# A change to a kernel

A Trainium2 kernel in raw Bass. Each change is traced through the code before it is run; then its result is given, and at the end why.

## The inputs

The reference program's inputs, by name, type and shape:

~~~text
x: float32 [32, 64, 512]
ctx_4096: float32 [32, 64, 512]
mask_1x1xSxS2_ff0: float32 [1, 1, 64, 64]
g_xattn: float32 [1]
g_ffn: float32 [1]
L0_xattn_Wq: float32 [4096, 512]
L0_xattn_Wk: float32 [1024, 512]
L0_xattn_Wv: float32 [1024, 512]
L0_xattn_Wo: float32 [512, 4096]
L0_xattn_q_norm_w: float32 [128]
L0_xattn_k_norm_w: float32 [128]
L0_ffn_gate_w: float32 [16, 512]
L0_ffn_w_gate_up: float32 [16, 256, 512]
L0_ffn_w_down: float32 [16, 512, 128]
L0_ffn_shared_w_gate_up: float32 [1024, 512]
L0_ffn_shared_w_down: float32 [512, 512]
~~~

## The kernel

This version passes the check below. Parts that the changes do not touch are left out, as marked.

~~~python
from contextlib import ExitStack
import numpy as np
import concourse.bass as bass
from concourse import mybir
F32 = mybir.dt.float32
F32R = mybir.dt.float32r
BF16 = mybir.dt.bfloat16
I32 = mybir.dt.int32
U32 = mybir.dt.uint32
ALU = mybir.AluOpType
ACT = mybir.ActivationFunctionType
AX = mybir.AxisListType.X
P = 128
B, S, D = 32, 64, 512
T = B * S
KD = D // P
H, KVH, HD = 32, 8, 128
HG = H // KVH
NT = T // P
CT = 2 * P
NC = T // CT
CB = CT // S
STEPS = KVH * NC
E, EI = 16, 128
SI = 512
NB = (2 * T + E * (P - 1)) // P
PAIRS = (NB - 3) // 2
EPS = 1e-5
LN2_GROUPS = ((0, 8), (8, 14), (14, 16))
KV_PIECES = ((0, 1024), (1024, 2048), (2048, 4096), (4096, 6144), (6144, 8192))
def build(nc, x, ctxT, wk, wv, w_att, w_shd, mask, g_x, g_f, q_w, k_w, gate, w_gu, w_dn, out):
    kbuf = nc.dram_tensor("kbuf", [STEPS, P, CT], F32, kind="Internal").ap()
    vbuf = nc.dram_tensor("vbuf", [STEPS, P, CT], F32, kind="Internal").ap()
    h2buf = nc.dram_tensor("h2buf", [T, D], F32, kind="Internal").ap()
    ybuf = nc.dram_tensor("ybuf", [NB * P, D], F32, kind="Internal").ap()
    slotbuf = nc.dram_tensor("slotbuf", [NB * P, 1], I32, kind="Internal").ap()
# ... lines 37 to 40 left out
    with ExitStack() as ctx:
        def sb(name, shape, dt=F32, stack=ctx):
            return stack.enter_context(nc.sbuf_tensor(name, shape, dt))
        def sem(name):
            return ctx.enter_context(nc.semaphore(name))
# ... lines 46 to 66 left out
        with ExitStack() as a:
            W = [[sb(f"w{p}{'hl'[q]}", [P, 4096], F32R, a) for q in range(2)] for p in range(2)]
# ... lines 69 to 92 left out
            ve1 = sb("ve1", [P, 1], F32, a)
            rs1 = sb("rs1", [P, 1], F32, a)
        with ExitStack() as a:
            qs = sb("qs", [P, 2, CB, 2, S], F32, a)
            sq = sb("sq", [P, 2, CB, 2, S], F32, a)
            pb = sb("pb", [P, 8, S], F32, a)
            sqb = sb("sqb", [P, 3, 2, CB, 2, S], BF16, a)
            pt = [sb(f"pt{'hl'[q]}", [P, 2, HG * S], F32R, a) for q in range(2)]
            ah = sb("ah", [P, 2, HG, 2, S], F32R, a)
            al = sb("al", [P, 2, HG, 2, S], F32R, a)
            kt = sb("kt", [P, CB, S], F32, a)
            vt = sb("vt", [P, 2, HD], F32, a)
            wraw = sb("wraw", [P, 512], F32, a)
            vhl = [sb(f"vt{'hl'[q]}", [P, 2, HD], F32R, a) for q in range(2)]
            onec = sb("onec", [P, 1], BF16, a)
            qv = sb("qv", [P, 8], F32, a)
            qr = sb("qr", [P, 8], F32, a)
            mx = sb("mx", [P, 8], F32, a)
            sm = sb("sm", [P, 8], F32, a)
            rc = sb("rc", [P, 8], F32, a)
        with ExitStack() as a:
            h2 = [sb(f"h2{q}", [P, D], F32, a) for q in range(4)]
            draw = sb("draw", [P, 4 * D], F32, a)
# ... lines 116 to 152 left out
        PS = [ctx.enter_context(nc.psum_tensor(f"ps{q}", [P, 512], F32)) for q in range(8)]
# ... lines 154 to 164 left out
        w0_in, w_hi, w_lo, acc_zero = sem("w0_in"), sem("w_hi"), sem("w_lo"), sem("acc_zero")
        wr_in, kt_in, vt_in = sem("wr_in"), sem("kt_in"), sem("vt_in")
        q_done, q_copy, q_sq, ss_done, q_var, q_rt = (
            sem("q_done"), sem("q_copy"), sem("q_sq"), sem("ss_done"), sem("q_var"), sem("q_rt"))
        s_done, s_scaled, s_masked, s_max, s_sub, s_exp, s_sum, s_rcp, p_ready = (
            sem("s_done"), sem("s_scaled"), sem("s_masked"), sem("s_max"), sem("s_sub"), sem("s_exp"),
            sem("s_sum"), sem("s_rcp"), sem("p_ready"))
        sq_pool, sq_b1, sq_r, sq_b2, sq_b3, v_split, pT_hi = (
            sem("sq_pool"), sem("sq_b1"), sem("sq_r"), sem("sq_b2"), sem("sq_b3"), sem("v_split"), sem("pT_hi"))
        pT_done, pT_evac, pv_done, a_hi, a_lo, o_done, acc_done = (
            sem("pT_done"), sem("pT_evac"), sem("pv_done"), sem("a_hi"), sem("a_lo"), sem("o_done"),
            sem("acc_done"))
        x3_in, x1_done, st_done, mv_done, var3, rt3, nb_ok, h2_done, h2_act, h2_stored, h2T_done, h2T_hi, h2T_lo = (
            [sem("x3_in0"), sem("x3_in1")], sem("x1_done"), sem("st_done"), sem("mv_done"), sem("var3"), sem("rt3"),
            sem("nb_ok"), sem("h2_done"), sem("h2_act"), [sem(f"h2_stored{q}") for q in range(4)], sem("h2T_done"), sem("h2T_hi"), sem("h2T_lo"))
        shd_in, shd_hi, shd_lo = sem("shd_in"), sem("shd_hi"), sem("shd_lo")
# ... lines 181 to 198 left out
        dve_mark, pool_mark = sem("dve_mark"), sem("pool_mark")
        block = ctx.enter_context(nc.Block())
        @block.sync
        def _(sp):
# ... lines 203 to 240 left out
            sp.dma_start(graw[:], gate).then_inc(g_in, 16)
            def next_loads(i, x_tiles=None):
                sp.wait_ge(s_done, i + 1)
                sp.dma_start(kt[:].rearrange("p b t -> p (b t)"), kbuf[i + 1]).then_inc(kt_in, 16)
                sp.wait_ge(v_split, 2 * i + 2)
                sp.dma_start(vt[:].rearrange("p b t -> p (b t)"), vbuf[i + 1]).then_inc(vt_in, 16)
                if x_tiles is not None:
                    x_tiles()
                sp.wait_ge(w_hi, i + 8)
                sp.wait_ge(w_lo, i + 8)
                sp.dma_start(wraw[:], w_att[i + NC]).then_inc(wr_in, 16)
# ... lines 252 to 258 left out
                def x_tiles():
                    for q in range(2):
                        sp.wait_ge(x1_done, 2 * t + 1 + q)
                        sp.dma_start(xt3[q][:], x[2 * t + 2 + q]).then_inc(x3_in[q], 16)
# ... lines 263 to 287 left out
            def load_gate_up(c, done=wgu_in):
                sp.wait_ge(gu_done, 8 * c + 8)
                sp.dma_start(wgu[:, bass.ds(4 * c, 4), :],
                             w_gu[bass.ds(4 * c, 4)].rearrange("e p n -> p e n")).then_inc(done, 16)
# ... lines 292 to 296 left out
            def store_block(b, q):
                sp.wait_ge(ye_ok, b + 3)
                sp.dma_start(y_t[b], ye[q][:]).then_inc(y_st[q], 16)
# ... lines 300 to 310 left out
        def _(pool):
# ... lines 312 to 324 left out
            pool.iota(iota_e[:], pattern=[[1, E]], base=0, channel_multiplier=0,
                      allow_small_or_imprecise_dtypes=True).then_inc(pool_const, 1)
            pool.iota(iota_b[:], pattern=[[1, NB]], base=0, channel_multiplier=0,
                      allow_small_or_imprecise_dtypes=True).then_inc(pool_const, 1)
            pool.iota(tok[:], pattern=[[P, NT]], base=0, channel_multiplier=1).then_inc(pool_const, 1)
            pool.wait_ge(pool_const, 10)
# ... lines 331 to 334 left out
                pool.tensor_tensor(kr[:], kv_[:], mhalf[:, 0:KVH], ALU.pow).then_inc(k_rt, 1)
            pool.wait_ge(kvw_lo, len(KV_PIECES))
            pool.memset(accf[:, 4096:8192], 0.0).then_inc(acc_zero, 1)
            pool.wait_ge(hT_lo, NT)
            pool.wait_ge(v_stored, 16 * NT + 16)
            pool.wait_ge(k_stored, 16 * NT + 16)
            pool.memset(onec[:], 1.0).then_inc(acc_zero, 1)
            for t in (ah, al):
                pool.memset(t[:, 1].rearrange("p h b s -> p (h b s)").bitcast(F32), 0.0).then_inc(acc_zero, 1)
            def split_squares(j):
                flat = lambda t: t.rearrange("p b h s -> p (b h s)")
                part = [flat(sqb[:, z, 0]) for z in range(3)]
                pool.wait_ge(q_sq, 2 * j + 1)
                pool.wait_ge(sq_b1, 2 * j + 1)
                pool.tensor_tensor(flat(sq[:, 0]), flat(sq[:, 0]), part[0], ALU.subtract).then_inc(sq_pool, 1)
                pool.wait_ge(sq_pool, 3 * j + 1)
                pool.sem_inc(pool_mark, 1)
                pool.tensor_copy(part[1], flat(sq[:, 0])).then_inc(sq_pool, 1)
                pool.wait_ge(sq_pool, 3 * j + 2)
                pool.tensor_tensor(part[2], flat(sq[:, 0]), part[1], ALU.subtract).then_inc(sq_pool, 1)
            def inverse_root(j):
                pool.wait_ge(q_var, j + 1)
                pool.tensor_tensor(qr[:], qv[:], mhalf[:, 0:8], ALU.pow).then_inc(q_rt, 1)
            def split_v(j):
                pool.wait_ge(vt_in, 16 * j + 16)
                pool.wait_ge(pv_done, 2 * j + 2)
                pool.sem_inc(pool_mark, 1)
                pool.tensor_copy(vhl[0][:], vt[:]).then_inc(v_split, 1)
                pool.wait_ge(v_split, 2 * j + 1)
                pool.tensor_tensor(vhl[1][:], vt[:], vhl[0][:], ALU.subtract).then_inc(v_split, 1)
            split_squares(0)
            inverse_root(0)
            split_v(0)
            pool.wait_ge(w_hi, 8)
            pool.wait_ge(w_lo, 8)
            pool.memset(accf[:, 0:4096], 0.0).then_inc(acc_zero, 1)
            with pool.Fori(1, STEPS) as j:
                split_squares(j)
                inverse_root(j)
                split_v(j)
            for z, (n0, n1) in enumerate(LN2_GROUPS):
                pool.wait_ge(var3, z + 1)
                pool.tensor_tensor(rs3[:, n0:n1], ve3[:, n0:n1], mhalf[:, 0:n1 - n0], ALU.pow).then_inc(rt3, 1)
            pool.wait_ge(shd_hi, 1)
            pool.wait_ge(o_done, 2 * STEPS + 1)
            pool.tensor_tensor(W[1][0][:, 2048:4096], draw[:], W[1][0][:, 0:2048], ALU.subtract).then_inc(shd_lo, 1)
            pool.wait_ge(slot_ok, 1)
            pool.wait_ge(zero_st, 16)
            for s in range(2):
                for n in range(NT):
                    pool.indirect_dma_start(slotbuf, bass.IndirectOffsetOnAxis(sli[:, s, n:n + 1], 0),
                                            tok[:, n:n + 1], None).then_inc(scat, 16)
            pool.wait_ge(sidx_ok, 1)
            for q in range(4):
                pool.wait_ge(h2_stored[q], 16 * (NT // 4) + 16)
            def gather_block(b, q):
                pool.wait_ge(xgT_done, b + 1)
                pool.tensor_copy(icur[q][:], sidx[:, bass.ds(b, 1)]).then_inc(ic_ok, 1)
                pool.wait_ge(ic_ok, b + 1)
                pool.sem_inc(pool_mark, 1)
                pool.indirect_dma_start(xg[q][:], None, h2buf,
                                        bass.IndirectOffsetOnAxis(icur[q][:, 0:1], 0)).then_inc(xg_in[q], 16)
# ... lines 397 to 408 left out
        def group_of(n):
            return 1 + sum(n >= n1 for n0, n1 in LN2_GROUPS)
        def h2_ready(n):
            if n < 4:
                return h2_done, n + 1
            return (h2_done, 5 + (n - 5) // 2) if n % 2 else (h2_act, 1 + (n - 4) // 2)
        def pv_view(bp, b2):
            return PS[4 + b2][:, bp * 256:(bp + 1) * 256].rearrange("p (h s) -> p h s", s=S)
        def split_product(pe, dst, l_hi, l_lo, r_hi, r_lo, first, last):
            pe.matmul(dst, l_hi, r_lo, start=first, stop=False)
            pe.matmul(dst, l_lo, r_hi, start=False, stop=False)
            return pe.matmul(dst, l_hi, r_hi, start=False, stop=last)
        @block.tensor
        def _(pe):
# ... lines 423 to 426 left out
            def kv_half(j, cp, tt):
                for k in range(KD):
                    if j == 0 and k % 2 == 0:
                        pe.wait_ge(kvw_lo, k // 2 + 1)
                    w = slice((j % 2) * 2048 + k * 512, (j % 2) * 2048 + (k + 1) * 512)
                    ts = slice(tt * P, (tt + 1) * P)
                    mm = split_product(pe, PS[j][:], c_hi[cp][:, k, ts], c_lo[cp][:, k, ts],
                                       W[j // 2][0][:, w], W[j // 2][1][:, w], k == 0, k == KD - 1)
                return mm
# ... lines 436 to 462 left out
            def q_head(hp, h, chunk, w):
                for k in range(KD):
                    c0 = k * 512 + (2 * hp + h) * P
                    hc = [hT[:, bass.ds(chunk, 1), x_, k, :].rearrange("p a t -> p (a t)") for x_ in range(2)]
                    mm = split_product(pe, PS[hp][:, h * CT:(h + 1) * CT], w[0][:, c0:c0 + P],
                                       w[1][:, c0:c0 + P], hc[0], hc[1], k == 0, k == KD - 1)
                return mm
            def scores(j):
                pe.wait_ge(q_copy, 2 * j + 2)
                pe.wait_ge(kt_in, 16 * j + 16)
                for hp in range(2):
                    for b in range(CB):
                        for h in range(2):
                            mm = pe.matmul(PS[3][h * S:(h + 1) * S, (CB * hp + b) * S:(CB * hp + b + 1) * S],
                                           qs[:, hp, b, h], kt[:, b, :], start=True, stop=True)
                mm.then_inc(s_done, 1)
            def q_sums(j):
                pe.wait_ge(sq_pool, 3 * j + 3)
                pe.wait_ge(sq_b1, 2 * j + 2)
                pe.wait_ge(sq_b2, j + 1)
                pe.wait_ge(sq_b3, j + 1)
                for hp in range(2):
                    for b in range(CB):
                        for z in range(3):
                            mm = pe.matmul(PS[2][:, CB * hp + b:CB * hp + b + 1],
                                           sqb[:, z, hp, b].rearrange("p h s -> p (h s)"), onec[:],
                                           start=(z == 0), stop=(z == 2))
                mm.then_inc(ss_done, 1)
            def project_out(bp, w_o, heads):
                for h in heads:
                    c0 = 2048 + h * 512
                    lh, ll = (t[:, bp, h].rearrange("p b s -> p (b s)") for t in (ah, al))
                    mm = split_product(pe, PS[6 + bp][:], lh, ll, w_o[0][:, c0:c0 + 512],
                                       w_o[1][:, c0:c0 + 512], h == 0, h == HG - 1)
                if heads[-1] == HG - 1:
                    mm.then_inc(o_done, 1)
            def transpose_probs(i):
                for m in range(4):
                    if m % 2 == 0:
                        pe.wait_ge(p_ready, 2 * i + 1 + m // 2)
                    src = pb[:, CB * (m // 2) + 2 * (m % 2):CB * (m // 2) + 2 * (m % 2) + 2, :]
                    mm = pe.transpose(PS[2 + m % 2][:, m // 2 * P:(m // 2 + 1) * P], src.rearrange("p b s -> p (b s)"), ident[:])
                mm.then_inc(pT_done, 1)
            def probs_v(i):
                pe.wait_ge(v_split, 2 * i + 2)
                pe.wait_ge(a_hi, 4 * i + 4)
                pe.wait_ge(a_lo, 4 * i + 4)
                for bp in range(2):
                    pe.wait_ge(pT_hi, 2 * i + 1 + bp)
                    pe.wait_ge(pT_evac, 2 * i + 1 + bp)
                    for z, (v_part, p_part) in enumerate(((0, 1), (1, 0), (0, 0))):
                        for b2 in range(2):
                            rows = slice(b2 * S, (b2 + 1) * S)
                            mm = pe.matmul(PS[4 + b2][:, bp * 256:(bp + 1) * 256], vhl[v_part][rows, bp, :],
                                           pt[p_part][rows, bp, :], start=(z == 0), stop=(z == 2))
                            if bp == 1 and z == 2:
                                mm.then_inc(pv_done, 1)
            def step(i, chunk_q, w_q, w_o, w_before, q_ready, o_ready):
                if q_ready is not None:
                    pe.wait_ge(w_lo, q_ready)
                pe.wait_ge(sq_b1, 2 * i + 1)
                q_head(0, 0, chunk_q, w_q)
                q_head(0, 1, chunk_q, w_q).then_inc(q_done, 1)
                pe.wait_ge(sq_b1, 2 * i + 2)
                q_head(1, 0, chunk_q, w_q)
                transpose_probs(i)
                q_head(1, 1, chunk_q, w_q).then_inc(q_done, 1)
                probs_v(i)
                scores(i + 1)
                pe.wait_ge(acc_done, 2 * i + 1)
                project_out(1, w_before, (0, 1, 2))
                q_sums(i + 1)
                project_out(1, w_before, (3,))
                pe.wait_ge(w_lo, o_ready)
                pe.wait_ge(a_hi, 4 * i + 6)
                pe.wait_ge(a_lo, 4 * i + 6)
                pe.wait_ge(acc_done, 2 * i + 2)
                project_out(0, w_o, (0, 1, 2, 3))
            pe.wait_ge(w_lo, 4)
# ... lines 542 to 544 left out
            scores(0)
            pe.wait_ge(acc_zero, 4)
            q_sums(0)
            def group(i0, p, last=False):
                step(i0, 1, W[p], W[p], W[1 - p], None, i0 + 8)
                with pe.Fori(0, NC - 2) as t:
                    step(i0 + 1 + t, t + 2, W[p], W[p], W[p], None, i0 + 8)
                if not last:
                    step(i0 + NC - 1, 0, W[1 - p], W[p], W[p], i0 + 12, i0 + 8)
# ... lines 554 to 573 left out
            def transpose_h2(n):
                pe.wait_ge(*h2_ready(n))
                if n >= 4:
                    pe.wait_ge(h2T_lo, n - 3)
                for k in range(KD):
                    mm = pe.transpose(PS[n % 4][:, k * P:(k + 1) * P], h2[n % 4][:, k * P:(k + 1) * P], ident[:])
                mm.then_inc(h2T_done, 1)
# ... lines 581 to 595 left out
            def gate_up(c, it, halves=(0, 1)):
                if halves[0] == 0:
                    pe.wait_ge(act_f, 4 * c + it + 1)
                for u in halves:
                    for k in range(KD):
                        c0 = k * 2 * SI + u * SI + it * P
                        mm = split_product(pe, PS[2 * (it % 2) + u][:], W[0][0][:, c0:c0 + P],
                                           W[0][1][:, c0:c0 + P], hT[:, bass.ds(2 * c, 2), 0, k, :],
                                           hT[:, bass.ds(2 * c, 2), 1, k, :], k == 0, k == KD - 1)
                    mm.then_inc(gu_done, 1)
            def down(c, it):
                pe.wait_ge(act_lo, 4 * c + it + 1)
                for tl in range(4):
                    if it == 0:
                        pe.wait_ge(sh_done, 4 * c + tl + 1)
                    c0 = it * 512
                    mm = split_product(pe, PS[4 + tl][:], W[1][1][:, c0 + tl * P:c0 + (tl + 1) * P],
                                       W[1][1][:, 2048 + c0 + tl * P:2048 + c0 + (tl + 1) * P],
                                       W[1][0][:, c0:c0 + 512], W[1][0][:, 2048 + c0:2048 + c0 + 512],
                                       it == 0, it == 3)
                    if it == 3:
                        mm.then_inc(dn_done, 1)
            def shared(c):
                for it in range(3):
                    gate_up(c, it)
                down(c, 0)
                gate_up(c, 3)
                for it in range(1, 4):
                    down(c, it)
# ... lines 625 to 656 left out
            def expert_T(b, q):
                pe.wait_ge(xg_in[q], 8 * (b - q) + 16)
                for k in range(KD):
                    mm = pe.transpose(PS[q][:, k * P:(k + 1) * P], xg[q][:, k * P:(k + 1) * P], ident[:])
                mm.then_inc(xgT_done, 1)
            def expert_gate_up(b, q, e, ks):
                for k in ks:
                    mm = pe.matmul(PS[2 + q][:, 0:2 * EI], xgT[q][:, k, :],
                                   wgu[:, bass.ds(e, 1), k * 2 * EI:(k + 1) * 2 * EI].rearrange("p a n -> p (a n)"),
                                   start=(k == 0), stop=(k == KD - 1))
                if ks[-1] == KD - 1:
                    mm.then_inc(eg_done, 1)
            def expert_of(b, early=False):
                e = pe.value_load(ebi[0:1, bass.ds(b, 1)], min_val=0, max_val=E - 1)
                if early:
                    return e, pe.value_load(ebw[0:1, bass.ds(b, 1)], min_val=16, max_val=32)
                return e
            def expert_down(b, q):
                e = expert_of(b)
                pe.wait_ge(eT_evac, b + 1)
                pe.wait_ge(ye_ok, b + 1)
                pe.matmul(PS[5 + q][:], acteT[:], wdn[:, bass.ds(e, 1), :].rearrange("p a n -> p (a n)"),
                          start=True, stop=True).then_inc(ed_done, 1)
# ... lines 680 to 722 left out
        def _(act):
# ... lines 724 to 726 left out
            act.wait_ge(ctx_in, 16)
            act.copy(c_hi[0][:], craw[:]).then_inc(ctx_hi, 1)
            for z, (c0, c1) in enumerate(KV_PIECES):
                act.wait_ge(kvw_in[z], 16)
                act.copy(W[c0 // 4096][0][:, c0 % 4096:c0 % 4096 + c1 - c0], accf[:, c0:c1]).then_inc(kvw_hi, 1)
            act.wait_ge(setup_in, 96)
            act.activation(tg[:], gcol[:], ACT.Tanh).then_inc(const_act, 1)
            act.wait_ge(const_dve, 1)
            def split_first(slices):
                for z in slices:
                    act.copy(W[0][0][:, z * 512:(z + 1) * 512], accf[:, z * 512:(z + 1) * 512]).then_inc(w_hi, 1)
            def kv_tile(c, n, cp, tt, n_last=False):
                if tt == 1:
                    act.wait_ge(ctx_in, 16 * c + 32)
                    act.copy(c_hi[1 - cp][:], craw[:]).then_inc(ctx_hi, 1)
                for j in range(2):
                    act.wait_ge(k_done, 2 * n + 1 + j)
                    act.activation(ksq[:, j].rearrange("p g d -> p (g d)"), PS[j][:],
                                   ACT.Square).then_inc(k_sq, 1)
                if n_last:
                    act.wait_ge(w0_in, 16)
                    act.wait_ge(k_done, 2 * NT)
                    split_first(range(0, 4))
                act.wait_ge(v_stored, 16 * n + 16)
                for j in range(2):
                    act.wait_ge(v_done, 2 * n + 1 + j)
                    act.copy(vo[:, j * 512:(j + 1) * 512], PS[2 + j][:]).then_inc(v_evac, 1)
                act.wait_ge(hT_done, n + 1)
                act.copy(hT[:, bass.ds(c, 1), 0, :, tt * P:(tt + 1) * P].rearrange("p a k t -> p (a k) t"),
                         PS[6][:].rearrange("p (k t) -> p k t", k=KD)).then_inc(hT_hi, 1)
                act.wait_ge(k_stored, 16 * n + 16)
                for j in range(2):
                    act.wait_ge(kT_done, 2 * n + 1 + j)
                    act.activation(ko[:, 4 * j:4 * j + 4, :].rearrange("p g t -> p (g t)"), PS[4 + j][:],
                                   ACT.Copy, scale=wqk[:, 0:1]).then_inc(kT_evac, 1)
# ... lines 762 to 771 left out
            def q_out(hp, j):
                act.wait_ge(q_done, 2 * j + 1 + hp)
                act.copy(qs[:, hp], q_view(hp)).then_inc(q_copy, 1)
            def squares(hp, j):
                act.wait_ge(ss_done, j + 1)
                act.activation(sq[:, hp], q_view(hp), ACT.Square).then_inc(q_sq, 1)
                act.activation(sqb[:, 0, hp], q_view(hp), ACT.Square).then_inc(sq_b1, 1)
            def squares_2(j):
                act.wait_ge(sq_r, j + 1)
                act.copy(sqb[:, 1, 1], sq[:, 1]).then_inc(sq_b2, 1)
            def exps(j):
                for hp in range(2):
                    act.wait_ge(s_sub, 2 * j + 1 + hp)
                    act.activation(pb[:, CB * hp:CB * hp + CB, :], pb[:, CB * hp:CB * hp + CB, :], ACT.Exp).then_inc(
                        s_exp, 1)
            for hp in range(2):
                q_out(hp, 0)
                squares(hp, 0)
            squares_2(0)
            split_first(range(4, 8))
            exps(0)
            def probs_hi(i):
                act.wait_ge(pT_done, i + 1)
                for bp in range(2):
                    act.copy(pt[0][:, bp, :], PS[2 + bp][:, 0:HG * S]).then_inc(pT_hi, 1)
            def a_hi_tile(i, bp):
                if bp == 1:
                    act.wait_ge(o_done, 2 * i + 1)
                    act.wait_ge(a_lo, 4 * i + 6)
                for b2 in range(2):
                    act.wait_ge(pv_done, 2 * i + 3 + b2)
                    act.copy(ah[:, bp, :, b2, :], pv_view(bp, b2)).then_inc(a_hi, 1)
            def split_slice(i, w, sl):
                act.wait_ge(wr_in, 16 * i + 16)
                act.copy(w[0][:, bass.ds(sl * 512, 512)] if not isinstance(sl, int) else
                         w[0][:, sl * 512:(sl + 1) * 512], wraw[:]).then_inc(w_hi, 1)
            def act_step(i, w, sl):
                act.wait_ge(s_done, i + 1)
                q_out(0, i + 1)
                squares(0, i + 1)
                probs_hi(i)
                q_out(1, i + 1)
                squares(1, i + 1)
                a_hi_tile(i, 0)
                squares_2(i + 1)
                a_hi_tile(i, 1)
                split_slice(i, w, sl)
                exps(i + 1)
            with act.Fori(0, KVH // 2 - 1) as gg:
                for p in range(2):
                    i0 = 2 * NC * gg + NC * p
# ... lines 823 to 825 left out
            act.wait_ge(const_dve, 2)
            act.copy(g_hl[:, :, 0:E], graw[:].rearrange("p (k e) -> p k e", k=KD)).then_inc(g_hi_ok, 1)
            for p in range(2):
                i0 = STEPS - 2 * NC + NC * p
# ... lines 830 to 835 left out
            act.wait_ge(shd_in, 16)
            act.copy(W[1][0][:, 0:2048], draw[:]).then_inc(shd_hi, 1)
            for n in range(NT):
                act.wait_ge(h2T_done, n + 1)
# ... lines 840 to 847 left out
            for c in range(4):
                act.wait_ge(lg_done, c + 1)
                act.copy(lgT[:, c * 512:(c + 1) * 512], PS[4 + c][0:E, :]).then_inc(lg_evac, 1)
                act.copy(lgT2[:, c * 512:(c + 1) * 512], PS[4 + c][2 * E:3 * E, :]).then_inc(lg_evac, 1)
            def xT_out(b, q):
                act.wait_ge(xgT_done, b + 3)
                act.copy(xgT[q][:].rearrange("p k t -> p (k t)"), PS[q][:]).then_inc(xgT_evac, 1)
            def silu_split(c, first=False):
                for it in range(4):
# ... lines 857 to 865 left out
                    act.wait_ge(act_f, 4 * c + it + 3)
                    act.copy(W[1][1][:, it * 512:(it + 1) * 512], aft[0][:]).then_inc(act_hi, 1)
            silu_split(0, first=True)
            with act.Fori(1, 3) as c:
                silu_split(c)
            silu_split(3)
            def silu(b, q):
                act.wait_ge(eg_done, b + 1)
                act.activation(sge[:], PS[2 + q][:, 0:EI], ACT.Silu).then_inc(e_sil, 1)
            xT_out(1, 1)
            silu(0, 0)
            def act_block(b, q):
                if not isinstance(b, int) or b + 2 < NB:
                    act.wait_ge(eg_done, b + 1)
                    xT_out(b + 2, q)
                act.wait_ge(e_act, b + 1)
                silu(b + 1, 1 - q)
# ... lines 883 to 888 left out
        def _(dve):
# ... lines 890 to 895 left out
            dve.wait_ge(ctx_hi, 1)
            dve.tensor_tensor(c_lo[0][:], craw[:], c_hi[0][:], ALU.subtract).then_inc(ctx_lo, 1)
            for z, (c0, c1) in enumerate(KV_PIECES):
                dve.wait_ge(kvw_hi, z + 1)
                cs = slice(c0 % 4096, c0 % 4096 + c1 - c0)
                dve.tensor_tensor(W[c0 // 4096][1][:, cs], accf[:, c0:c1], W[c0 // 4096][0][:, cs],
                                  ALU.subtract).then_inc(kvw_lo, 1)
            dve.wait_ge(setup_in, 96)
            dve.tensor_tensor(wqk[:], qkw[:, 0:1], qkw[:, 1:2], ALU.mult).then_inc(const_dve, 1)
            def rest_first(slices):
                for z in slices:
                    dve.wait_ge(w_hi, z + 1)
                    cs = slice(z * 512, (z + 1) * 512)
                    dve.tensor_tensor(W[0][1][:, cs], accf[:, cs], W[0][0][:, cs], ALU.subtract).then_inc(w_lo, 1)
            def kv_tile(c, n, cp, tt, n_last=False):
                dve.wait_ge(x_in, 16 * n + 16)
                dve.bn_stats(st1[:], xt[tt][:]).then_inc(ln_st, 1)
                dve.wait_ge(ln_st, n + 1)
                dve.sem_inc(dve_mark, 1)
                dve.bn_aggr(mv1[:], st1[:]).then_inc(ln_mv, 1)
                dve.wait_ge(ln_mv, n + 1)
                dve.tensor_scalar(ve1[:], mv1[:, 1:2], EPS, None, ALU.add).then_inc(ln_var, 1)
                if tt == 1:
                    dve.wait_ge(ctx_hi, c + 2)
                    dve.tensor_tensor(c_lo[1 - cp][:], craw[:], c_hi[1 - cp][:],
                                      ALU.subtract).then_inc(ctx_lo, 1)
                dve.wait_ge(ln_rt, n + 1)
                dve.tensor_scalar(h1[:], xt[tt][:], mv1[:, 0:1], rs1[:, 0:1], ALU.subtract,
                                  ALU.mult).then_inc(h_done, 1)
                dve.wait_ge(k_sq, 2 * n + 2)
                dve.tensor_reduce(kss[:], ksq[:].rearrange("p j g d -> p (j g) d"), AX,
                                  ALU.add).then_inc(k_ss, 1)
                dve.wait_ge(k_ss, n + 1)
                dve.tensor_scalar(kv_[:], kss[:], 1.0 / HD, EPS, ALU.mult, ALU.add).then_inc(k_var, 1)
                dve.wait_ge(k_rt, n + 1)
                for j in range(2):
                    dve.tensor_tensor(kn[:, 4 * j:4 * j + 4, :],
                                      PS[j][:].rearrange("p (g d) -> p g d", d=HD),
                                      kr[:, 4 * j:4 * j + 4].unsqueeze(2).to_broadcast([P, 4, HD]),
                                      ALU.mult).then_inc(kn_done, 1)
                if n_last:
                    rest_first(range(0, 4))
                dve.wait_ge(hT_hi, n + 1)
                ts = slice(tt * P, (tt + 1) * P)
                dve.tensor_tensor(hT[:, bass.ds(c, 1), 1, :, ts].rearrange("p a k t -> p (a k) t"),
                                  PS[6][:].rearrange("p (k t) -> p k t", k=KD),
                                  hT[:, bass.ds(c, 1), 0, :, ts].rearrange("p a k t -> p (a k) t"),
                                  ALU.subtract).then_inc(hT_lo, 1)
            with dve.Fori(0, NC // 2 - 1) as m:
                for cp in range(2):
                    for tt in range(2):
                        kv_tile(2 * m + cp, 4 * m + 2 * cp + tt, cp, tt)
            for n in range(NT - 4, NT):
                kv_tile(n // 2, n, n // 2 % 2, n % 2, n_last=(n == NT - 1))
            def squares_rest(j):
                dve.wait_ge(sq_b1, 2 * j + 2)
                dve.wait_ge(q_sq, 2 * j + 2)
                dve.tensor_tensor(sq[:, 1], sq[:, 1], sqb[:, 0, 1], ALU.subtract).then_inc(sq_r, 1)
            def squares_last(j):
                dve.wait_ge(sq_r, j + 1)
                dve.wait_ge(sq_b2, j + 1)
                dve.tensor_tensor(sqb[:, 2, 1], sq[:, 1], sqb[:, 1, 1], ALU.subtract).then_inc(sq_b3, 1)
            def add_out(count, bp, tile):
                dve.wait_ge(o_done, count)
                dst = accf[:, bass.ds(tile * D, D)] if not isinstance(tile, int) else \
                    accf[:, tile * D:(tile + 1) * D]
                dve.tensor_tensor(dst, PS[6 + bp][:], dst, ALU.add).then_inc(acc_done, 1)
            def a_rest(i, bp):
                for b2 in range(2):
                    dve.wait_ge(a_hi, 4 * i + 5 + 2 * bp + b2)
                    dve.tensor_tensor(al[:, bp, :, b2, :], pv_view(bp, b2), ah[:, bp, :, b2, :],
                                      ALU.subtract).then_inc(a_lo, 1)
            def softmax(j, *meanwhile):
                per_row = lambda t: t[:].unsqueeze(2).to_broadcast([P, 8, S])
                dve.wait_ge(ss_done, j + 2)
                dve.tensor_scalar(qv[:], PS[2][:, 0:8], HD * EPS, None, ALU.add).then_inc(q_var, 1)
                half = lambda t, hp: t[:, CB * hp:CB * hp + CB, :]
                half_row = lambda t, hp: t[:, CB * hp:CB * hp + CB].unsqueeze(2).to_broadcast([P, CB, S])
                if meanwhile:
                    meanwhile[0]()
                dve.wait_ge(q_rt, j + 1)
                dve.wait_ge(s_done, j + 1)
                dve.tensor_tensor(pb[:], PS[3][:].rearrange("p (b s) -> p b s", s=S), per_row(qr),
                                  ALU.mult).then_inc(s_scaled, 1)
                dve.wait_ge(s_scaled, j + 1)
                dve.tensor_tensor(pb[:], pb[:], maskb[:].unsqueeze(1).to_broadcast([P, 8, S]),
                                  ALU.add).then_inc(s_masked, 1)
                dve.wait_ge(s_masked, j + 1)
                dve.tensor_reduce(mx[:], pb[:], AX, ALU.max).then_inc(s_max, 1)
                dve.wait_ge(s_max, j + 1)
                for hp in range(2):
                    dve.tensor_tensor(half(pb, hp), half(pb, hp), half_row(mx, hp), ALU.subtract).then_inc(s_sub, 1)
                if meanwhile:
                    meanwhile[1]()
                dve.wait_ge(s_exp, 2 * j + 2)
                dve.tensor_reduce(sm[:], pb[:], AX, ALU.add).then_inc(s_sum, 1)
                dve.wait_ge(s_sum, j + 1)
                dve.reciprocal(rc[:], sm[:]).then_inc(s_rcp, 1)
                dve.wait_ge(s_rcp, j + 1)
                for hp in range(2):
                    dve.tensor_tensor(half(pb, hp), half(pb, hp), half_row(rc, hp), ALU.mult).then_inc(p_ready, 1)
            def probs_lo(i):
                for bp in range(2):
                    dve.wait_ge(pT_hi, 2 * i + 1 + bp)
                    dve.tensor_tensor(pt[1][:, bp, :], PS[2 + bp][:, 0:HG * S], pt[0][:, bp, :],
                                      ALU.subtract).then_inc(pT_evac, 1)
            def slice_lo(i, w, sl):
                dve.wait_ge(w_hi, i + 9)
                ws = bass.ds(sl * 512, 512) if not isinstance(sl, int) else slice(sl * 512, (sl + 1) * 512)
                dve.tensor_tensor(w[1][:, ws], wraw[:], w[0][:, ws], ALU.subtract).then_inc(w_lo, 1)
            def residual(n, b):
                row = acc[:, n, :] if isinstance(n, int) else acc[:, bass.ds(n, 1), :].rearrange("p a d -> p (a d)")
                st = st3[:, n, :] if isinstance(n, int) else st3[:, bass.ds(n, 1), :].rearrange("p a d -> p (a d)")
                dve.wait_ge(x3_in[b], 8 * (n - b) + 16)
                dve.scalar_tensor_tensor(out=row, in0=row, scalar=tg[:, 0:1], in1=xt3[b][:],
                                         op0=ALU.mult, op1=ALU.add).then_inc(x1_done, 1)
                dve.wait_ge(x1_done, n + 1)
                dve.bn_stats(st, row).then_inc(st_done, 1)
            def dve_step(i, w, sl, tile, tile_before, complete=(None, None)):
                probs_lo(i)
                if complete[0] is not None:
                    residual(complete[0], 1)
                squares_rest(i + 1)
                a_rest(i, 0)
                squares_last(i + 1)
                if complete[1] is not None:
                    residual(complete[1], 0)
                def while_root():
                    add_out(2 * i + 1, 1, tile_before)
                    a_rest(i, 1)
                softmax(i + 1, while_root, lambda: add_out(2 * i + 2, 0, tile))
                slice_lo(i, w, sl)
            dve.wait_ge(v_stored, 16 * NT + 16)
            dve.wait_ge(k_stored, 16 * NT + 16)
            squares_rest(0)
            squares_last(0)
            softmax(0, lambda: rest_first(range(4, 8)), lambda: None)
            dve.wait_ge(pool_const, 10)
            dve.tensor_copy(trib[:], tri[:]).then_inc(tri_ok, 1)
            dve.memset(g_hl[:].rearrange("p k e -> p (k e)").bitcast(F32), 0.0).then_inc(const_dve, 1)
            dve.wait_ge(acc_zero, 5)
            def group(i0, p):
                dve_step(i0, W[1 - p], 0, 0, NT - 1)
                with dve.Fori(0, NC - 2) as t:
                    dve_step(i0 + 1 + t, W[1 - p], t + 1, 2 * t + 2, 2 * t + 1)
                dve_step(i0 + NC - 1, W[1 - p], NC - 1, NT - 2, NT - 3)
# ... lines 1042 to 1046 left out
            dve.tensor_tensor(g_hl[:, :, 2 * E:3 * E], graw[:].rearrange("p (k e) -> p k e", k=KD), g_hl[:, :, 0:E],
                              ALU.subtract).then_inc(g_lo_ok, 1)
            group(STEPS - 2 * NC, 0)
            i0 = STEPS - NC
# ... lines 1051 to 1055 left out
            def statistics(z):
                n0, n1 = LN2_GROUPS[z]
                for n in range(n0, n1):
                    dve.wait_ge(st_done, n + 1)
                    dve.bn_aggr(mv3[:, n, :], st3[:, n, :]).then_inc(mv_done, 1)
                dve.wait_ge(mv_done, n1)
                dve.tensor_scalar(ve3[:, n0:n1], mv3[:, n0:n1, 1], EPS, None, ALU.add).then_inc(var3, 1)
            def normalise(n):
                dve.wait_ge(rt3, group_of(n))
                if n >= 4:
                    dve.wait_ge(h2_stored[n % 4], 16 * (n // 4) + 16)
                dve.tensor_scalar(h2[n % 4][:], acc[:, n, :], mv3[:, n, 0:1], rs3[:, n:n + 1], ALU.subtract,
                                  ALU.mult).then_inc(h2_done, 1)
            def shift(z):
                ts = slice(*LN2_GROUPS[z])
                dve.wait_ge(rt3, z + 1)
                dve.scalar_tensor_tensor(out=nb3[:, ts], in0=mv3[:, ts, 0], scalar=-1.0, in1=rs3[:, ts],
                                         op0=ALU.mult, op1=ALU.mult).then_inc(nb_ok, 1)
            def h2T_rest(n):
                dve.wait_ge(h2T_hi, n + 1)
                part = [hT[:, n // 2, x_, :, (n % 2) * P:(n % 2 + 1) * P] for x_ in range(2)]
                dve.tensor_tensor(part[1], PS[n % 4][:].rearrange("p (k t) -> p k t", k=KD), part[0],
                                  ALU.subtract).then_inc(h2T_lo, 1)
            i = STEPS - 1
            add_out(2 * i + 1, 1, 13)
# ... lines 1081 to 1111 left out
            def shared_in(c, it):
                dve.wait_ge(sil, 4 * c + it + 1)
                dve.wait_ge(gu_done, 8 * c + 2 * it + 2)
                if not (isinstance(c, int) and c == 0 and it == 0):
                    dve.wait_ge(act_lo, 4 * c + it)
                dve.tensor_tensor(aft[0][:], PS[2 * (it % 2) + 1][:], sgt[0][:], ALU.mult).then_inc(act_f, 1)
                dve.wait_ge(act_f, 4 * c + it + 3)
                dve.wait_ge(act_hi, 4 * c + it + 1)
                dve.tensor_tensor(W[1][1][:, 2048 + it * 512:2048 + (it + 1) * 512], aft[0][:],
                                  W[1][1][:, it * 512:(it + 1) * 512], ALU.subtract).then_inc(act_lo, 1)
            def shared_out(c):
                for tl in range(4):
                    dve.wait_ge(dn_done, 4 * c + tl + 1)
                    n = 4 * c + tl
                    dst = accf[:, n * D:(n + 1) * D] if isinstance(n, int) else accf[:, bass.ds(n * D, D)]
                    dve.scalar_tensor_tensor(out=dst, in0=PS[4 + tl][:], scalar=tg[:, 1:2], in1=dst,
                                             op0=ALU.mult, op1=ALU.add).then_inc(sh_done, 1)
            def shared(c):
                for it in range(4):
                    shared_in(c, it)
                shared_out(c)
            links = [0]
            def link(ins):
                links[0] += 1
                ins.then_inc(rt_dve, 1)
                dve.wait_ge(rt_dve, links[0])
# ... lines 1138 to 1202 left out
            def gated(b, q):
                dve.wait_ge(e_sil, b + 1)
                dve.tensor_tensor(acte[:], PS[2 + q][:, EI:2 * EI], sge[:], ALU.mult).then_inc(e_act, 1)
            gated(0, 0)
            def dve_block(b, q):
                dve.wait_ge(eT_done, b + 1)
                dve.tensor_copy(acteT[:], PS[4][:, 0:P]).then_inc(eT_evac, 1)
                if not isinstance(b, int) or b + 1 < NB:
                    gated(b + 1, 1 - q)
                dve.wait_ge(ed_done, b + 1)
                dve.wait_ge(y_st[q], 8 * (b - q) + 16)
                dve.tensor_copy(ye[q][:], PS[5 + q][:]).then_inc(ye_ok, 1)
# ... lines 1215 to 1237 left out
def kernel(**inputs):
# ... lines 1239 to 1243 left out
    def by_k(w):
        return w.reshape(w.shape[0], KD, P).transpose(2, 1, 0)
    def halves(w):
        return pt(by_k(w).reshape(P, KD, 2, 512).transpose(0, 2, 1, 3).reshape(P, 4096))
# ... lines 1248 to 1269 left out
    aps = {k: nc.dram_tensor(f"in_{k}", v.shape, mybir.dt.from_np(v.dtype), kind="ExternalInput").ap()
           for k, v in arrays.items()}
    out = nc.dram_tensor("out_0", (NT, P, D), F32, kind="ExternalOutput").ap()
# ... lines 1273 to 1276 left out
~~~

## The check

Each version is built for the chip and then run in the instruction-level simulator with its race detector on. The run must end, and the outputs must be finite and agree with the reference within bounds. A version can fail by a data race, a semaphore race, a deadlock, NaN or inf, wrong values, a read of memory that it has not written, or a refusal by the build. The simulator fills memory that was never written with NaN and refuses most reads of bytes that still belong to an earlier tile.

## Change 1, to the kernel above

~~~diff
--- before.py
+++ after.py
@@ -96,7 +96,8 @@
             qs = sb("qs", [P, 2, CB, 2, S], F32, a)
             sq = sb("sq", [P, 2, CB, 2, S], F32, a)
             pb = sb("pb", [P, 8, S], F32, a)
-            sqb = sb("sqb", [P, 3, 2, CB, 2, S], BF16, a)
+            sst = sb("sst", [P, 8, 32], F32, a)
+            sb("below_draw", [P, 1280], F32, a)
             pt = [sb(f"pt{'hl'[q]}", [P, 2, HG * S], F32R, a) for q in range(2)]
             ah = sb("ah", [P, 2, HG, 2, S], F32R, a)
             al = sb("al", [P, 2, HG, 2, S], F32R, a)
@@ -104,7 +105,7 @@
             vt = sb("vt", [P, 2, HD], F32, a)
             wraw = sb("wraw", [P, 512], F32, a)
             vhl = [sb(f"vt{'hl'[q]}", [P, 2, HD], F32R, a) for q in range(2)]
-            onec = sb("onec", [P, 1], BF16, a)
+            ones32 = sb("ones32", [P, 32], F32, a)
             qv = sb("qv", [P, 8], F32, a)
             qr = sb("qr", [P, 8], F32, a)
             mx = sb("mx", [P, 8], F32, a)
@@ -169,8 +170,7 @@
         s_done, s_scaled, s_masked, s_max, s_sub, s_exp, s_sum, s_rcp, p_ready = (
             sem("s_done"), sem("s_scaled"), sem("s_masked"), sem("s_max"), sem("s_sub"), sem("s_exp"),
             sem("s_sum"), sem("s_rcp"), sem("p_ready"))
-        sq_pool, sq_b1, sq_r, sq_b2, sq_b3, v_split, pT_hi = (
-            sem("sq_pool"), sem("sq_b1"), sem("sq_r"), sem("sq_b2"), sem("sq_b3"), sem("v_split"), sem("pT_hi"))
+        ss_turned, v_split, pT_hi = sem("ss_turned"), sem("v_split"), sem("pT_hi")
         pT_done, pT_evac, pv_done, a_hi, a_lo, o_done, acc_done = (
             sem("pT_done"), sem("pT_evac"), sem("pv_done"), sem("a_hi"), sem("a_lo"), sem("o_done"),
             sem("acc_done"))
@@ -338,20 +338,9 @@
             pool.wait_ge(hT_lo, NT)
             pool.wait_ge(v_stored, 16 * NT + 16)
             pool.wait_ge(k_stored, 16 * NT + 16)
-            pool.memset(onec[:], 1.0).then_inc(acc_zero, 1)
+            pool.memset(ones32[:], 1.0).then_inc(acc_zero, 1)
             for t in (ah, al):
                 pool.memset(t[:, 1].rearrange("p h b s -> p (h b s)").bitcast(F32), 0.0).then_inc(acc_zero, 1)
-            def split_squares(j):
-                flat = lambda t: t.rearrange("p b h s -> p (b h s)")
-                part = [flat(sqb[:, z, 0]) for z in range(3)]
-                pool.wait_ge(q_sq, 2 * j + 1)
-                pool.wait_ge(sq_b1, 2 * j + 1)
-                pool.tensor_tensor(flat(sq[:, 0]), flat(sq[:, 0]), part[0], ALU.subtract).then_inc(sq_pool, 1)
-                pool.wait_ge(sq_pool, 3 * j + 1)
-                pool.sem_inc(pool_mark, 1)
-                pool.tensor_copy(part[1], flat(sq[:, 0])).then_inc(sq_pool, 1)
-                pool.wait_ge(sq_pool, 3 * j + 2)
-                pool.tensor_tensor(part[2], flat(sq[:, 0]), part[1], ALU.subtract).then_inc(sq_pool, 1)
             def inverse_root(j):
                 pool.wait_ge(q_var, j + 1)
                 pool.tensor_tensor(qr[:], qv[:], mhalf[:, 0:8], ALU.pow).then_inc(q_rt, 1)
@@ -362,14 +351,12 @@
                 pool.tensor_copy(vhl[0][:], vt[:]).then_inc(v_split, 1)
                 pool.wait_ge(v_split, 2 * j + 1)
                 pool.tensor_tensor(vhl[1][:], vt[:], vhl[0][:], ALU.subtract).then_inc(v_split, 1)
-            split_squares(0)
             inverse_root(0)
             split_v(0)
             pool.wait_ge(w_hi, 8)
             pool.wait_ge(w_lo, 8)
             pool.memset(accf[:, 0:4096], 0.0).then_inc(acc_zero, 1)
             with pool.Fori(1, STEPS) as j:
-                split_squares(j)
                 inverse_root(j)
                 split_v(j)
             for z, (n0, n1) in enumerate(LN2_GROUPS):
@@ -477,16 +464,11 @@
                                            qs[:, hp, b, h], kt[:, b, :], start=True, stop=True)
                 mm.then_inc(s_done, 1)
             def q_sums(j):
-                pe.wait_ge(sq_pool, 3 * j + 3)
-                pe.wait_ge(sq_b1, 2 * j + 2)
-                pe.wait_ge(sq_b2, j + 1)
-                pe.wait_ge(sq_b3, j + 1)
-                for hp in range(2):
-                    for b in range(CB):
-                        for z in range(3):
-                            mm = pe.matmul(PS[2][:, CB * hp + b:CB * hp + b + 1],
-                                           sqb[:, z, hp, b].rearrange("p h s -> p (h s)"), onec[:],
-                                           start=(z == 0), stop=(z == 2))
+                pe.wait_ge(q_sq, 2 * j + 2)
+                squares = sq[:].rearrange("p a b h s -> p (a b) (h s)")
+                for r in range(4):
+                    rows = slice(32 * r, 32 * r + 32)
+                    mm = pe.matmul(PS[2][rows, 0:256], ones32[:], squares[:, :, rows], start=True, stop=True)
                 mm.then_inc(ss_done, 1)
             def project_out(bp, w_o, heads):
                 for h in heads:
@@ -520,19 +502,18 @@
             def step(i, chunk_q, w_q, w_o, w_before, q_ready, o_ready):
                 if q_ready is not None:
                     pe.wait_ge(w_lo, q_ready)
-                pe.wait_ge(sq_b1, 2 * i + 1)
+                pe.wait_ge(q_sq, 2 * i + 1)
                 q_head(0, 0, chunk_q, w_q)
                 q_head(0, 1, chunk_q, w_q).then_inc(q_done, 1)
-                pe.wait_ge(sq_b1, 2 * i + 2)
+                pe.wait_ge(q_sq, 2 * i + 2)
                 q_head(1, 0, chunk_q, w_q)
                 transpose_probs(i)
                 q_head(1, 1, chunk_q, w_q).then_inc(q_done, 1)
                 probs_v(i)
                 scores(i + 1)
+                q_sums(i + 1)
                 pe.wait_ge(acc_done, 2 * i + 1)
-                project_out(1, w_before, (0, 1, 2))
-                q_sums(i + 1)
-                project_out(1, w_before, (3,))
+                project_out(1, w_before, (0, 1, 2, 3))
                 pe.wait_ge(w_lo, o_ready)
                 pe.wait_ge(a_hi, 4 * i + 6)
                 pe.wait_ge(a_lo, 4 * i + 6)
@@ -775,10 +756,6 @@
             def squares(hp, j):
                 act.wait_ge(ss_done, j + 1)
                 act.activation(sq[:, hp], q_view(hp), ACT.Square).then_inc(q_sq, 1)
-                act.activation(sqb[:, 0, hp], q_view(hp), ACT.Square).then_inc(sq_b1, 1)
-            def squares_2(j):
-                act.wait_ge(sq_r, j + 1)
-                act.copy(sqb[:, 1, 1], sq[:, 1]).then_inc(sq_b2, 1)
             def exps(j):
                 for hp in range(2):
                     act.wait_ge(s_sub, 2 * j + 1 + hp)
@@ -787,7 +764,6 @@
             for hp in range(2):
                 q_out(hp, 0)
                 squares(hp, 0)
-            squares_2(0)
             split_first(range(4, 8))
             exps(0)
             def probs_hi(i):
@@ -813,7 +789,6 @@
                 q_out(1, i + 1)
                 squares(1, i + 1)
                 a_hi_tile(i, 0)
-                squares_2(i + 1)
                 a_hi_tile(i, 1)
                 split_slice(i, w, sl)
                 exps(i + 1)
@@ -947,14 +922,6 @@
                         kv_tile(2 * m + cp, 4 * m + 2 * cp + tt, cp, tt)
             for n in range(NT - 4, NT):
                 kv_tile(n // 2, n, n // 2 % 2, n % 2, n_last=(n == NT - 1))
-            def squares_rest(j):
-                dve.wait_ge(sq_b1, 2 * j + 2)
-                dve.wait_ge(q_sq, 2 * j + 2)
-                dve.tensor_tensor(sq[:, 1], sq[:, 1], sqb[:, 0, 1], ALU.subtract).then_inc(sq_r, 1)
-            def squares_last(j):
-                dve.wait_ge(sq_r, j + 1)
-                dve.wait_ge(sq_b2, j + 1)
-                dve.tensor_tensor(sqb[:, 2, 1], sq[:, 1], sqb[:, 1, 1], ALU.subtract).then_inc(sq_b3, 1)
             def add_out(count, bp, tile):
                 dve.wait_ge(o_done, count)
                 dst = accf[:, bass.ds(tile * D, D)] if not isinstance(tile, int) else \
@@ -968,7 +935,9 @@
             def softmax(j, *meanwhile):
                 per_row = lambda t: t[:].unsqueeze(2).to_broadcast([P, 8, S])
                 dve.wait_ge(ss_done, j + 2)
-                dve.tensor_scalar(qv[:], PS[2][:, 0:8], HD * EPS, None, ALU.add).then_inc(q_var, 1)
+                dve.transpose(sst[:].rearrange("p b r -> p (b r)"), PS[2][:, 0:256]).then_inc(ss_turned, 1)
+                dve.wait_ge(ss_turned, j + 1)
+                dve.tensor_scalar(qv[:], sst[:, :, 0], HD * EPS, None, ALU.add).then_inc(q_var, 1)
                 half = lambda t, hp: t[:, CB * hp:CB * hp + CB, :]
                 half_row = lambda t, hp: t[:, CB * hp:CB * hp + CB].unsqueeze(2).to_broadcast([P, CB, S])
                 if meanwhile:
@@ -1015,9 +984,7 @@
                 probs_lo(i)
                 if complete[0] is not None:
                     residual(complete[0], 1)
-                squares_rest(i + 1)
                 a_rest(i, 0)
-                squares_last(i + 1)
                 if complete[1] is not None:
                     residual(complete[1], 0)
                 def while_root():
@@ -1027,8 +994,6 @@
                 slice_lo(i, w, sl)
             dve.wait_ge(v_stored, 16 * NT + 16)
             dve.wait_ge(k_stored, 16 * NT + 16)
-            squares_rest(0)
-            squares_last(0)
             softmax(0, lambda: rest_first(range(4, 8)), lambda: None)
             dve.wait_ge(pool_const, 10)
             dve.tensor_copy(trib[:], tri[:]).then_inc(tri_ok, 1)
~~~

### Trace

1. Hunks in order.
 - Buffers: `sqb` (BF16) becomes `sst` [P,8,32] F32 plus an unnamed `below_draw` [P,1280]. `onec` becomes `ones32` [P,32] F32.
 - Semaphores: `sq_pool`, `sq_b1`, `sq_r`, `sq_b2`, `sq_b3` go; `ss_turned` comes.
 - Pool: memset of `ones32`; `split_squares` removed in three places.
 - PE: `q_sums` is now four matmuls into `PS[2][rows, 0:256]`. `step` waits `q_sq` for `sq_b1`, and `q_sums(i + 1)` moves ahead of `project_out(1, ...)`.
 - ACT: the second Square and `squares_2` go.
 - DVE: `squares_rest` and `squares_last` go; `softmax` gains a transpose from PS[2] into `sst`, and `qv` reads `sst[:, :, 0]`.

2. Layout. CB = 256/64 = 4. `sqb` held 3·2·4·2·64 = 3072 BF16 elements, 6144 B. `sst` takes 8·32·4 = 1024 B and `below_draw` 5120 B, together 6144 B. With `qs` 4096, `sq` 4096 and `pb` 2048 in front, `pt` still starts at 16384. The four `h2` tiles take 8192 B and `draw` another 8192 B, so `draw` still ends at 16384, over `pb` and the old `sqb` range. `ones32` is 128 B against 2 B plus any padding, so only `qv`, `qr`, `mx`, `sm`, `rc` move, by at most 126 B. The total cannot be formed and the growth is small. Lines 116 to 152, which place later buffers of the third stack, are left out.

3. Does new aliasing race with the first phase? `ones32` is written after `pool.wait_ge(hT_lo, NT)`, `v_stored` and `k_stored`. `hT_lo` is the last DVE action of each k/v tile, after `hT_hi` and the `kn` products. `sst`, `qv`, `mx`, `sm` and `rc` are written by DVE after its own `v_stored` and `k_stored` waits, and after `ss_done`. `qr` is written by Pool after `q_var`. The printed users of the first phase are behind those waits.

4. And with the third phase? `sst` lies under `draw`. Its last read produces `q_var` of the last softmax, and later in that softmax come `p_ready` and the PE reads of `pb`, also under `draw`. The load of `draw` is in left-out lines; any load late enough for `pb` is late enough for `sst`. `sq` under `h2` is last read by `q_sums(STEPS-1)`, which DVE has waited for through `ss_done`.

5. Operands of the matmul. `squares` is [P, 8, 128], and `[:, :, rows]` is [P,8,32], 256 columns. The stationary operand is [128,32] and the output [32,256] fp32, 1024 B inside one 2 KiB bank. Outputs start at partitions 0, 32, 64, 96; the Trainium skill's TensorE page lists those four as column tile positions. Does one `start=True` wipe another's bits? On its PSUM page a clear covers the bank times the written quadrants, and each r writes its own quadrant and closes at once. The same page lets column tiles share a bank. Who wrote `ones32`? The Pool memset, second increment of `acc_zero`: accf, ones32, ah, al make 4, and `pe.wait_ge(acc_zero, 4)` stands before `q_sums(0)`.

6. Values. `PS[2][32r+m, 32·blk+x]` is the sum over the 128 head elements of `sq[p, blk, 32r+x]`, equal for all m. A transpose of each 32×32 block gives `sst[32r+i, blk, j]` = sum for row 32r+i, for every j. For r=3, i=5, blk=6, partition 101 holds the sum of row 101 of block 6. `scores` puts (h s) on partitions h·64+s and block CB·hp+b on columns, and (a b) gives the same blk. So `sst[:, :, 0]` is [P,8] in the order that `qr` needs. The squares remain fp32 and take an fp32 matmul, as the scores do.

7. Is the transpose legal? The Trainium skill's VectorE page gives independently transposed 32×32 blocks with SBUF output; its PSUM page lets VectorE read PSUM at any dtype. Input and output are both [128,256] fp32, multiples of 32. An explicit rule for an fp32 PSUM source of this instruction is not stated, so a small build risk remains. The read after it waits `ss_turned` ≥ j+1, one increment per softmax: j=0 waits 1, j=1 waits 2, the last waits STEPS.

8. Does `PS[2]` collide now that 256 columns are used? In step i, `transpose_probs(i)` writes columns 0:256 of PS[2] and PS[3]. `probs_v(i)` waits `pT_hi` and `pT_evac` up to 2i+2, so both ACT and DVE reads are complete before `q_sums(i + 1)`. The next writer, `transpose_probs(i+1)`, waits `p_ready` ≥ 2i+3, which DVE gives only after `ss_turned`. For i=0 the counts are 2 and 3; for i=5, 12 and 13. Before `q_sums(0)` the bank held V tiles read by ACT. `q_sq` ≥ 2 comes from later ACT instructions, and the PSUM page calls that queue strict FIFO, with `v_evac` stores completed as well through `v_stored` on DVE and Pool. The PE lines just before it are left out.

9. Lifetime of `sq`. ACT writes `sq[:, hp]` for j after `ss_done` ≥ j+1; `q_sums(j)` brings the count to j+2, since `softmax(j)` waits j+2 (the first increment is in left-out lines). So squares for j=1 wait 2, meaning `q_sums(0)` has finished reading; a middle j=6 waits 7, after `q_sums(5)`. PE reads only after `q_sq` ≥ 2j+2, both halves.

10. PS[0] and PS[1] reuse. `q_head(0, ...)` of step i formerly waited on the second Square; that read no longer exists. `q_sq` ≥ 2i+1 now covers the only Square of PS[0], while `scores(i)` already waited `q_copy` ≥ 2i+2. PS[1] waits 2i+2. In step 0 those are 1 and 2. Closed for the loop trips and the last.

11. Deadlock from the moved `q_sums`? It needs `squares(1, i+1)`, which follows `probs_hi(i)`, `q_done` 2i+4 and `ss_done` i+2. All of those come from PE instructions earlier in step i or before; `a_hi_tile(i, 1)`, which needs `o_done`, comes later on ACT. DVE reaches `add_out(2i+1, 1)` after `ss_done` i+3, and the projection waits for `acc_done` left by earlier additions, as printed. No cycle.

12. Waits lost with removed blocks. `a_rest` keeps its `a_hi` waits and `a_hi_tile(i,1)` keeps `a_lo` 4i+6, so ACT and DVE remain on separate banks PS[4] and PS[5]. `qv` is rewritten only after `q_rt` of the previous trip; `qr` only after `s_scaled` has been waited. No printed line still names a removed semaphore or buffer.

13. Weighing. No race, cycle or wrong value follows from the printed lines. What remains is the legality of the fp32 transpose from PSUM and unseen placements near the 126 B shift. The riskiest new access is the 256-column write to PS[2], closed by `pe.wait_ge(pT_evac, 2 * i + 1 + bp)` before it and `p_ready` after it. The forecast is a pass.

Verdict before the run: it passes the check (chance of passing: 80 in 100).

### Result

The version passed the check. It also gave the right result on a Trainium2 chip.

## Why change 1 passed

A near version failed with a data race:

~~~text
RaceCondition: Single-core race (core 0)
WRITE(draw) without proper synchronization with prior op READ(pth) which is DVE instruction #1465, but this WRITE is only synchronized with DVE instructions through #1463. The current op is SDMA packets on HWDGE queue of SP (qSPDynamicHW) engines 0,1,2,3,4,5,6,7,8,9,10,11,12,13,14,15 (#274 on engine 0).
Prior Instruction I-6410 : DVE TensorTensor wait:S[pT_hi]>=127 out=[dt.float32r@ptl_set:[[512, 128], [1, 256]]] in=[dt.float32@ps2_set:[[512, 128], [1, 256]], dt.float32r@pth_set:[[512, 128], [1, 256]]] op=AluOpType.subtract  update:S[pT_evac]++1
[cut]
~~~

From that version to this one:

~~~diff
--- before.py
+++ after.py
@@ -98,4 +98,5 @@
             pb = sb("pb", [P, 8, S], F32, a)
             sst = sb("sst", [P, 8, 32], F32, a)
+            sb("below_draw", [P, 1280], F32, a)
             pt = [sb(f"pt{'hl'[q]}", [P, 2, HG * S], F32R, a) for q in range(2)]
             ah = sb("ah", [P, 2, HG, 2, S], F32R, a)
~~~

In the passing kernel `qs`, `sq`, `pb` and `sqb` take 4096 + 4096 + 2048 + 6144 = 16384 B, and `draw`, behind four `h2` tiles of 2048 B, covers bytes 8192 to 16384 of the same region. There `sqb` kept `pt` clear of `draw`.

`sst` needs only 1024 B. Without `sb("below_draw", [P, 1280], F32, a)`, `pt[0]` moves to 11264 to 13312 and `pt[1]` to 13312 to 15360, inside `draw`; `ah` starts at 15360 and overlaps too. The padding's 5120 B put `pt` back at 16384.

The near run's message names the pair: a DMA write to `draw` against a DVE read of `pth`, which waits `pT_hi` >= 127. In `probs_lo` that is 2·63 + 1 + 0, the first half of the last step. The load is ordered with DVE only through #1463, and the read is #1465. The load's own wait is left out. It suffices for the buffers now under `draw`, since this version passes: `sst` is last read before DVE gives the final `p_ready`.

The rule that decides comes from the code and the message: buffers of successive stacks share bytes, and a load must be ordered behind every reader of what lies beneath it. The sums computed through PS[2] are held by `pT_evac` before the write and `p_ready` after the read. The chip run was also right.

The trace in hindsight. The forecast was right. Step 2 decided it: 1024 + 5120 = 6144 B, so `pt` stays at 16384, where `draw` ends. The last step nevertheless named the PS[2] write as riskiest.

Step 11 is false in "left by earlier additions, as printed": the printed `add_out` calls give 2i increments of `acc_done` before `project_out(1, ...)` of step i, against 2i + 1 waited; for i = 0 that is none against 1. The remaining one must lie in left-out lines.

Steps 4, 8 and 9 also rested on left-out lines: the `draw` load, the PE lines before `scores(0)`, and the first `ss_done`. The result settles the fp32 transpose from PSUM (built, and right on the chip) and the shift of the small tiles by at most 126 B.

To carry over. When a buffer shrinks in a stack whose bytes a later phase reuses, recompute the start of every buffer behind it, and check that the later phase's loads wait for the readers of whatever has moved under them.
